# A change to a kernel

A Trainium2 kernel in raw Bass. Each change is traced through the code before it is run; then its result is given, and at the end why.

## The inputs

From the reference program:

~~~python
kernel_name = 'mk_dlrm_tower_d1_rec_r8_2dd2ba'
~~~

The reference program's inputs, by name, type and shape:

~~~text
dense_ctx: float32 [512, 16]
ids: int32 [512, 32]
tbl_0: float32 [1000, 16]
tbl_1: float32 [1250, 16]
tbl_2: float32 [125000, 16]
tbl_3: float32 [1000, 16]
tbl_4: float32 [1000, 16]
tbl_5: float32 [1000, 16]
tbl_6: float32 [1000, 16]
tbl_7: float32 [125000, 16]
tbl_8: float32 [1000, 16]
tbl_9: float32 [12500, 16]
tbl_10: float32 [12500, 16]
tbl_11: float32 [12500, 16]
tbl_12: float32 [1000, 16]
tbl_13: float32 [1000, 16]
tbl_14: float32 [1250, 16]
tbl_15: float32 [125000, 16]
tbl_16: float32 [1250, 16]
tbl_17: float32 [1250, 16]
tbl_18: float32 [1000, 16]
tbl_19: float32 [12500, 16]
tbl_20: float32 [125000, 16]
tbl_21: float32 [12500, 16]
tbl_22: float32 [1250, 16]
tbl_23: float32 [125000, 16]
tbl_24: float32 [125000, 16]
tbl_25: float32 [125000, 16]
tbl_26: float32 [1000, 16]
tbl_27: float32 [1000, 16]
tbl_28: float32 [1250, 16]
tbl_29: float32 [1000, 16]
tbl_30: float32 [1000, 16]
tbl_31: float32 [1250, 16]
W_top1: float32 [208, 512]
b_top1: float32 [512]
W_top2: float32 [512, 256]
b_top2: float32 [256]
W_top3: float32 [256, 1]
L0_rec_W0: float32 [32, 32, 64]
L0_rec_W1: float32 [32, 64, 64]
L0_rec_W2: float32 [32, 64, 64]
~~~

## The kernel

This version passes the check below. Parts that the changes do not touch are left out, as marked.

~~~python
from contextlib import ExitStack
import concourse.bass as bass
from concourse import mybir
B, M, D, K = 512, 32, 16, 64
P = 128
NCH = B // P
GRP = 512
PAIR = 2 * GRP
COLS = P * D
NT0 = M // 2 // 4 + 1
NQ = NT0 - 1
NT = M * K // P
# ... lines 13 to 25 stand in the diff
        self.x0, self.split, self.turn = x0, split, turn
# ... lines 27 to 33 stand in the diff
                if self.by_pool(ph, t):
# ... lines 35 to 41 stand in the diff
        return self.vector[ph, t] + (not self.by_pool(ph, t))
    def pool_after(self, ph, t):
# ... lines 44 to 80 stand in the diff
    ALU, ACT, AX = mybir.AluOpType, mybir.ActivationFunctionType, mybir.AxisListType
    ctx = ExitStack()
    with ctx:
        def sb(name, shape, dt=f32):
            return ctx.enter_context(nc.sbuf_tensor(name, shape, dt))
        def ps(name, shape, dt=f32):
            return ctx.enter_context(nc.psum_tensor(name, shape, dt))
        def sem(name):
            return ctx.enter_context(nc.semaphore(name))
        x0_dram = nc.dram_tensor("x0_dram", (NCH, 2, M, PAIR), f32, kind="Internal").ap()
        x0b = sb("x0b", [P, 2, NT, PAIR])
        w1_sb = sb("w1_sb", [P, NT, K])
        w2_sb = sb("w2_sb", [P, NT, K])
        w0_sb = sb("w0_sb", [P, NT0, K])
# ... lines 95 to 101 stand in the diff
        x0_t = sb("x0_t", [P, 2, COLS // P // 4 * K])
        ident_f = sb("ident_f", [P, P])
        x_pool = sb("x_pool", [P, 2, PAIR])
        z_v = sb("z_v", [P, RING_V, PAIR])
        z_g = sb("z_g", [P, RING_G, PAIR])
        z_a = sb("z_a", [P, RING_A, PAIR])
        x3 = sb("x3", [P, PAIR])
        features = sb("features", [P, 2, B])
        wt1_b = sb("wt1_b", [P, H1])
        b1_sb = sb("b1_sb", [P, H1 // P])
        b2_sb = sb("b2_sb", [P, H2 // P])
        raw = z_g[:, 0, 0:M * D].rearrange("p (q j d) -> p q j d", q=2, d=D)
        rows_first = z_a[:, 0, 0:M * D].rearrange("p (h j d) -> p h j d", h=2, d=D)
        base_sb = z_g[:, 1, 0:M].bitcast(i32)
        base_first_sb = z_g[:, 1, M:M + M // 2].bitcast(i32)
        early = x0b[:, 1, :, :].rearrange("p t c -> p (t c)")
        w0_all = early[0:M, 0:M * K]
        w0_all_t = early[0:M, M * K:2 * M * K]
# ... lines 120 to 125 stand in the diff
        wt3 = late[:, 4096:4098]
        h1 = late[:, 5120:5120 + H1 // P * B].rearrange("p (t c) -> p t c", c=B)
        h2 = late[:, 7168:7168 + H2 // P * B].rearrange("p (t c) -> p t c", c=B)
        y_sb = late[:, 8192:8192 + P]
        acc = ps("acc", [P, 2, GRP])
# ... lines 131 to 137 stand in the diff
        part0_done, rest1_done, part1_done = sem("part0_done"), sem("rest1_done"), sem("part1_done")
        split_done = sem("split_done")
        turn_done, parts_t_done = sem("turn_done"), sem("parts_t_done")
        x0_turned, x0_copied, ident_done = sem("x0_turned"), sem("x0_copied"), sem("ident_done")
        x0_stored = [sem(f"x0_stored_{p}") for p in range(2)]
        x0b_in = [[sem(f"x0b_in_{p}_{g}") for g in range(NG)] for p in range(2)]
        q_ready = sem("q_ready")
        z_v_made, z_g_made, z_a_made = sem("z_v_made"), sem("z_g_made"), sem("z_a_made")
        z_v_free, z_g_free, z_a_free = sem("z_v_free"), sem("z_g_free"), sem("z_a_free")
        x_ps_done = [sem(f"x_ps_done_{p}") for p in range(2)]
        acts_out = [sem(f"acts_out_{p}") for p in range(2)]
        acts_free = [sem(f"acts_free_{p}") for p in range(2)]
        gathered_first = [sem(f"gathered_first_{i}") for i in range(3)]
        ids_first_ready, ids_all_ready = sem("ids_first_ready"), sem("ids_all_ready")
        top_b_in = sem("top_b_in")
        shifted_a, shifted_v = sem("shifted_a"), sem("shifted_v")
        split_first = [sem(f"split_first_{p}") for p in range(2)]
        turn_first = [sem(f"turn_first_{p}") for p in range(2)]
        parts_t_a = [sem(f"parts_t_a_{p}") for p in range(2)]
# ... lines 157 to 168 stand in the diff
            return rows_first[p * K:(p + 1) * K, h, js, :].rearrange("p j d -> p d j")
        def layer0_z(n, first):
            return z_v[:, n % RING_V, :] if first else z_a[:, n % RING_A, :]
        def all_gathered(c):
            return 16 * M * c
        def steps_at(hooks, ph, t):
            for at, step in hooks:
                if at == (ph, t):
# ... lines 177 to 179 left out
        def _(sp):
            def load(c, p, g):
                for first, (lo, hi) in BANDS:
# ... lines 183 to 199 stand in the diff
                    .then_inc(ids_in, 16)
# ... lines 201 to 219 stand in the diff
            sp.wait_ge(y_done, 1)
            sp.dma_start(out.rearrange("(c b) o -> c (o b)", b=P), y_sb[0:P:P // NCH, :]).then_inc(y_out, 16)
# ... lines 222 to 277 stand in the diff
            act.dma_start(w0_sb[:, 0:NT0 - 1, :], w0_mh.rearrange("(t p) k -> p t k", p=P)).then_inc(w0_in, 16)
            act.dma_start(w0_add, w0_hm.rearrange("(t p) k -> p t k", p=P)).then_inc(w0_in, 16)
            act.dma_start(w0_all, w0.rearrange("m h k -> m (h k)")).then_inc(w0_in, 16)
            act.dma_start(w0_all_t, w0_t.rearrange("m h k -> m (h k)")).then_inc(w0_in, 16)
            act.dma_start(w0_twice, w0_diag).then_inc(w0_in, 16)
            for w_sb, w, loaded in ((w1_sb, w1, w1_in), (w2_sb, w2, w2_in)):
                for quarter, first in enumerate((NT, 0, 0, NT)):
                    half = w[first * K:(first + NT) * K, :].rearrange("(t q h) k -> q h t k", q=2, h=M)
                    act.dma_start(w_sb[quarter * M:(quarter + 1) * M, :, :], half[quarter % 2]).then_inc(loaded, 16)
            act.wait_ge(zero_done, 4)
            act.dma_start(wt1_b[0:K + D, :], w_top1[P:3 * K + D, :]).then_inc(top_b_in, 16)
            act.dma_start(features[K:K + D, 1, :], dense_t).then_inc(top_b_in, 16)
            act.dma_start(b1_sb[:, :], b_top1).then_inc(consts_in, 16)
            act.dma_start(b2_sb[:, :], b_top2).then_inc(consts_in, 16)
            def part0(lo=0, hi=M):
                act.activation(parts[:, :, 0, lo:hi], rows[:, lo:hi, :].rearrange("p m d -> p d m"),
                               ACT.Copy).then_inc(part0_done, 1)
            def part1(lo=0, hi=M):
                act.activation(parts[:, :, 1, lo:hi], rows[:, lo:hi, :].rearrange("p m d -> p d m"),
                               ACT.Copy).then_inc(part1_done, 1)
            def turn(c):
                act.wait_ge(turn_done, c)
                for p in range(2):
                    act.activation(parts_t[:, p * PAIR:(p + 1) * PAIR].rearrange("p (d b) -> p d b", b=K),
                                   turned.rearrange("p (d q b) -> p q d b", q=2, b=K)[:, p, :, :],
                                   ACT.Copy).then_inc(parts_t_done, 1)
            def store_first(p):
                act.wait_ge(x0_turned, p + 1)
                act.activation(x0_t[:, p, :].rearrange("p (h k b) -> p h k b", h=2, b=K),
                               x0_first_ps(p).rearrange("p (k h b) -> p h k b", k=2, b=K), ACT.Copy)\
                    .then_inc(x0_copied, 1)
                act.wait_ge(x0_copied, p + 1)
                for h in range(2):
                    act.dma_start(x0_dram[0, p, h * M // 2:(h + 1) * M // 2, :].rearrange("m (d n) -> (m d) n", n=P),
                                  x0_t[:, p, h * P:(h + 1) * P]).then_inc(x0_stored[p], 16)
            def store_x0(c):
                for p in range(2):
                    act.wait_ge(x0_stored[p], 16 * (c + 1))
                act.wait_ge(x0_turned, c + 2)
                act.activation(x0_t[:, :, :].rearrange("p q (k b) -> p q k b", b=K),
                               q_ps[:, 0:GRP].rearrange("p (k q b) -> p q k b", q=2, b=K), ACT.Copy)\
# ... lines 319 to 357 stand in the diff
                act.wait_ge(gathered_first[step], 16 * (hi - lo))
                act.activation(rows_first[mine, 0, js, :], raw[0:K, p, js, :], ACT.Copy).then_inc(shifted_a, 1)
                act.wait_ge(shifted_a, step + 1)
                act.wait_ge(shifted_v, step + 1)
                for k, made in ((0, part0_done), (1, part1_done)):
                    if k == 1:
                        act.wait_ge(rest1_done, step + 1)
                    for h in range(2):
                        last = act.activation(first_part(k, p, h, js), rest_first(p, h, js), ACT.Copy)
                    last.then_inc(made, 1)
            for i in range(2):
                first_parts(i, 0, *STEPS[i:i + 2])
                if i == 0:
                    store_first(0)
# ... lines 372 to 417 stand in the diff
                act.activation(h1[:, n, :], x_ps[:, n // 2, (n % 2) * GRP:(n % 2 + 1) * GRP], ACT.Relu,
                               bias=b1_sb[:, n:n + 1]).then_inc(mlp_act, 1)
            for n in range(H2 // P):
                act.wait_ge(mlp_mm, H1 // P + n + 1)
                act.activation(h2[:, n, :], q_ps[:, n * GRP:(n + 1) * GRP], ACT.Relu,
                               bias=b2_sb[:, n:n + 1]).then_inc(mlp_act, 1)
            act.wait_ge(mlp_mm, (H1 + H2) // P + 1)
            act.activation(y_sb, acc[:, 0, 0:P], ACT.Copy).then_inc(y_done, 1)
        @block.vector
        def _(dve):
            dve.wait_ge(ids_in, 48)
            dve.tensor_tensor(ids_first[:, :, :], ids_first[:, :, :],
                              base_first_sb.rearrange("p (o j) -> p o j", o=1).to_broadcast([P, 2, M // 2]),
# ... lines 431 to 436 stand in the diff
            dve.memset(features[K:P, 1, :], 0.0).then_inc(zero_done, 1)
            dve.wait_ge(ids_all_in, 32)
            dve.tensor_tensor(ids_all[:, :, :], ids_all[:, :, :],
                              base_sb.rearrange("p (o f) -> p o f", o=1).to_broadcast([P, NCH, M]),
                              ALU.add).then_inc(ids_all_ready, 1)
            for p in range(2):
                dve.sem_inc(acts_free[p], 1)
# ... lines 444 to 458 left out
            dve.sem_inc(w0_ready, 1)
# ... lines 460 to 469 left out
            def sums(layer, p, c):
                n = 3 * c + layer
# ... lines 472 to 479 stand in the diff
                def shift():
                    dve.wait_ge(gathered_first[step], 16 * (hi - lo))
                    dve.tensor_copy(rows_first[mine, 1, js, :], raw[K:P, p, js, :]).then_inc(shifted_v, 1)
                def rest1():
                    dve.wait_ge(part0_done, step + 1)
                    for h in range(2):
                        last = dve.tensor_tensor(rows_first[mine, h, js, :], rows_first[mine, h, js, :],
                                                 first_part(0, p, h, js).rearrange("p d j -> p j d"), ALU.subtract)
                    last.then_inc(rest1_done, 1)
                def rest2():
                    dve.wait_ge(part1_done, step + 1)
                    for h in range(2):
                        last = dve.tensor_tensor(first_part(2, p, h, js), rest_first(p, h, js),
                                                 first_part(1, p, h, js), ALU.subtract)
                    if hi == M // 2:
                        last.then_inc(split_first[p], 1)
                return [shift, rest1, rest2]
            def half_x(layer, p):
                for half in range(2):
                    made = dve.tensor_scalar(x_ps[half * K:(half + 1) * K, p, GRP:PAIR], acc[K:P, p, :], 0.0,
# ... lines 500 to 506 stand in the diff
                else:
                    hooks.append((SUM_BEFORE, lambda: sums(2, 1, c - 1)))
                if not last:
                    hooks += [(count.split[0], lambda: split1(c + 4)),
                              (count.split[1], lambda: split2(c + 4).then_inc(split_done, 1))]
                for ph in count.phases:
                    layer, p = ph
                    for t in range(NT):
                        steps_at(hooks, ph, t)
                        if count.by_pool(ph, t):
                            continue
# ... lines 518 to 529 stand in the diff
                for step in first_rests(i, 0, *STEPS[i:i + 2]):
# ... lines 531 to 542 stand in the diff
            pe.wait_ge(consts_in, 48)
            pe.wait_ge(zero_done, 2)
            ident = spread_sb[:, NT0, :]
            pe.sem_inc(z_v_free, RING_V)
            pe.sem_inc(z_g_free, RING_G)
            pe.sem_inc(z_a_free, RING_A)
            def turn_parts(c):
                pe.wait_ge(split_done, c)
                pe.wait_ge(x0_copied, c + 2)
                for d in range(D):
                    last = pe.transpose(turned[:, d * P:(d + 1) * P],
                                        parts[:, d, :, :].rearrange("p k m -> p (k m)"), ident)
                last.then_inc(turn_done, 1)
# ... lines 556 to 561 stand in the diff
                    last = pe.transpose(turned[:, col:col + K], parts[mine, d, :, :].rearrange("p k m -> p (k m)"),
                                        ident[mine, mine])
                    if d == D - 1 or p == 0 and d == D // 2 - 1:
                        last.then_inc(turn_first[p], 1)
            def spread_to(dst, j, p):
                for n in range(2):
                    cols = slice(p * PAIR + n * GRP, p * PAIR + (n + 1) * GRP)
                    last = pe.matmul(dst[:, n * GRP:(n + 1) * GRP], spread_sb[:, j, :], parts_t[:, cols],
                                     start=True, stop=True)
                return last
            def turn_x0_first(p):
# ... lines 573 to 575 left out
                for k in range(2):
                    last = pe.transpose(x0_first_ps(p)[:, k * P:(k + 1) * P],
                                        raw[:, p, :, :].rearrange("p j d -> p (j d)")[:, k:2 * P:2], ident_f[:, :])
                last.then_inc(x0_turned, 1)
            def turn_x0(c):
                pe.wait_ge(gathered, all_gathered(c))
                for k in range(4):
# ... lines 583 to 588 stand in the diff
                                     start=start, stop=stop)
                return last
            def layer0_steps(c, p):
                def first():
                    if p == 0:
# ... lines 594 to 600 stand in the diff
                    pe.wait_ge(acts_out[p], 3 * c + 1 if p else 3 * c)
                def tile(t):
                    n = p * NT0 + t
                    pe.wait_ge(z_a_made, c * AN + n + 1)
                    if t + 2 < NT0:
# ... lines 606 to 614 stand in the diff
                    hooks += zip(count.l0_pair0, layer0_steps(c + 1, 0))
                for ph in count.phases:
                    layer, p = ph
                    w = (w1_sb, w2_sb)[layer - 1]
# ... lines 619 to 632 stand in the diff
            for _ in range(WARM):
                pe.matmul(acc[:, 0, 0:P], ident, ident, start=True, stop=True)
            turn_x0_first(0)
# ... lines 636 to 655 stand in the diff
            pe.wait_ge(top_b_in, 32)
            for p in range(2):
                pe.wait_ge(acts_free[p], 3 * NCH)
            for n in range(H1 // P):
                pe.matmul(hidden1(n), wt1_a[:, n * P:(n + 1) * P], features[:, 0, :], start=True, stop=False)
            for cols in (slice(0, B - P), slice(B - P, B)):
                if cols.stop == B:
                    for p in range(2):
                        pe.wait_ge(acts_free[p], 3 * NCH + 1)
                for n in range(H1 // P):
                    last = pe.matmul(hidden1(n)[:, cols], wt1_b[:, n * P:(n + 1) * P], features[:, 1, cols],
                                     start=False, stop=cols.stop == B)
                    if cols.stop == B:
                        last.then_inc(mlp_mm, 1)
            for t in range(H1 // P):
                pe.wait_ge(mlp_act, t + 1)
                for n in range(H2 // P):
                    last = pe.matmul(q_ps[:, n * GRP:(n + 1) * GRP], wt2[:, t, n * P:(n + 1) * P], h1[:, t, :],
                                     start=(t == 0), stop=(t == H1 // P - 1))
                    if t == H1 // P - 1:
                        last.then_inc(mlp_mm, 1)
            pe.wait_ge(acts_out[0], 3 * NCH)
            for t in range(H2 // P):
                pe.wait_ge(mlp_act, H1 // P + t + 1)
                for c in range(NCH):
                    last = pe.matmul(acc[c * P // NCH:c * P // NCH + 1, 0, 0:P], wt3[:, t:t + 1],
                                     h2[:, t, c * P:(c + 1) * P], start=(t == 0), stop=(t == H2 // P - 1))
            last.then_inc(mlp_mm, 1)
def kernel(**inputs):
# ... lines 685 to 690 left out
    def give(name, a):
        a = np.ascontiguousarray(a)
        arrays[name] = a
        return nc.dram_tensor(name, a.shape, mybir.dt.from_np(a.dtype), kind="ExternalInput").ap()
# ... lines 695 to 703 left out
    args = [
# ... lines 705 to 722 left out
        nc.dram_tensor("y", (B, 1), mybir.dt.float32, kind="ExternalOutput").ap(),
# ... lines 724 to 727 left out
~~~

## The check

Each version is built for the chip and then run in the instruction-level simulator with its race detector on. The run must end, and the outputs must be finite and agree with the reference within bounds. A version can fail by a data race, a semaphore race, a deadlock, NaN or inf, wrong values, a read of memory that it has not written, or a refusal by the build. The simulator fills memory that was never written with NaN and refuses most reads of bytes that still belong to an earlier tile.

## Change 1, to the kernel above

~~~diff
--- before.py
+++ after.py
@@ -13,13 +13,13 @@
 TG = 2
 BANDS = ((0, (M, P - M)), (NT, (0, M)), (NT, (P - M, P)))
 NG = NT // TG
-AHEAD = 2
+SPREAD_V = 6
 H1, H2 = 512, 256
 RING_V = 5
 RING_G = 2
 RING_A = 2
 class Plan:
-    def __init__(self, phases, pool_tiles, gathers, l0_pair1, x0, split, turn, l0_pair0, sums):
+    def __init__(self, before, phases, pool_tiles, gathers, l0_pair1, x0, split, turn, l0_pair0, sums):
         self.phases, self.pool_tiles = phases, pool_tiles
         self.gathers = gathers
         self.l0_pair1 = l0_pair1
@@ -27,7 +27,7 @@
         self.l0_pair0 = l0_pair0
         self.sums = sums
         self.vector, self.pool = {}, {}
-        v = g = 0
+        v, g = before.ends if before else (0, 0)
         for ph in phases:
             for t in range(NT):
                 self.vector[ph, t], self.pool[ph, t] = v, g
@@ -35,7 +35,8 @@
                     g += 1
                 else:
                     v += 1
-        self.vector_total, self.pool_total = v, g
+            assert not self.by_pool(ph, NT - 1)
+        self.ends = v, g
     def by_pool(self, ph, t):
         return t in self.pool_tiles[ph]
     def vector_after(self, ph, t):
@@ -44,37 +45,40 @@
         return self.pool[ph, t] + self.by_pool(ph, t)
 SHARED = [(0, 0), (1, 0), (1, 1)]
 WARM = 28
+GATHERS_FIRST = M
 STEPS = (0, 11, M // 2)
-GATHERS_BEFORE = (8, 7)
-BODY = Plan(phases=[(1, 0), (1, 1), (2, 0), (2, 1)],
-            pool_tiles={(1, 0): (10, 13), (1, 1): (4, 7, 10, 11), (2, 0): (0, 2, 6, 9, 11, 13), (2, 1): (7, 13)},
-            gathers={(1, 0): (11, 5), (1, 1): (1, 0, 0, 0), (2, 0): (0, 0, 0, 0, 0, 0)},
-            l0_pair1=[((1, 0), 1), ((1, 0), 2), ((1, 0), 2), ((1, 0), 7), ((1, 0), 8), ((1, 0), 8)],
-            x0=((1, 1), 4), split=[((1, 1), 13), ((1, 1), 15)], turn=((2, 0), 4),
-            l0_pair0=[((2, 1), 2), ((2, 1), 4), ((2, 1), 4), ((2, 1), 6), ((2, 1), 7), ((2, 1), 9)],
-            sums={((1, 0), 6): (0, 0), ((1, 1), 1): (0, 1), ((1, 1), 10): (1, 0), ((2, 0), 8): (1, 1), ((2, 1), 7): (2, 0)})
-FIRST = Plan(phases=[(1, 0), (2, 0), (1, 1), (2, 1)],
-             pool_tiles={(1, 0): (11,), (2, 0): (6, 9, 12, 14), (1, 1): (1, 2, 5, 7, 10, 12, 13), (2, 1): (7, 13)},
-             gathers={(1, 0): (0,), (2, 0): (10, 5, 2, 0), (1, 1): (0, 0, 0, 0, 0, 0, 0)},
-             l0_pair1=[((1, 0), 8), ((1, 0), 9), ((1, 0), 10), ((1, 0), 10), ((2, 0), 0), ((2, 0), 0)],
-             x0=((2, 0), 14), split=[((1, 1), 0), ((1, 1), 1)], turn=((1, 1), 2),
-             l0_pair0=[((1, 1), 12), ((1, 1), 14), ((2, 1), 0), ((2, 1), 0), ((2, 1), 4), ((2, 1), 4)],
-             sums={((1, 0), 8): (0, 0), ((2, 0), 9): (0, 1), ((2, 0), 4): (1, 0), ((2, 1), 11): (1, 1), ((1, 1), 4): (2, 0)})
-PAIR1_SPLIT, PAIR1_X0, PAIR1_TURN = [((1, 0), 2), ((1, 0), 3), ((1, 0), 4)], ((1, 0), 2), ((1, 0), 5)
-LAST = Plan(phases=[(1, 0), (1, 1), (2, 0), (2, 1)],
+FIRST = Plan(None, phases=[(1, 0), (2, 0), (1, 1), (2, 1)],
+             pool_tiles={(1, 0): (), (2, 0): (), (1, 1): (3, 5, 8, 10, 13), (2, 1): (2, 4, 7, 9, 12)},
+             gathers={(1, 1): (0, 0, 0, 0, 0), (2, 1): (0, 0, 0, 0, 0)},
+             l0_pair1=[((2, 0), 5), ((2, 0), 6), ((2, 0), 7), ((2, 0), 9), ((2, 0), 11), ((2, 0), 13)],
+             x0=((1, 1), 1), split=[((1, 1), 3), ((1, 1), 6)], turn=((1, 1), 9),
+             l0_pair0=[((2, 1), 0), ((2, 1), 0), ((2, 1), 0), ((2, 1), 3), ((2, 1), 5), ((2, 1), 7)],
+             sums={((2, 0), 0): (0, 0), ((2, 0), 8): (1, 0), ((1, 1), 2): (0, 1), ((1, 1), 4): (2, 0), ((2, 1), 6): (1, 1)})
+SPREAD_LATER = [(i, ((1, 0), i // 2 - 2)) for i in range(6, 2 * (NT - SPREAD_V))]
+PAIR1_X0, PAIR1_SPLIT, PAIR1_TURN = ((1, 0), 4), [((1, 0), 8), ((1, 0), 15), ((2, 0), 1)], ((2, 0), 3)
+SECOND = Plan(FIRST, phases=[(1, 0), (1, 1), (2, 0), (2, 1)],
+              pool_tiles={(1, 0): (7, 13), (1, 1): (6, 12), (2, 0): (1, 3, 6, 8, 11, 13), (2, 1): (3, 8, 13)},
+              gathers={(1, 0): (14, 5), (1, 1): (8, 5), (2, 0): (0, 0, 0, 0, 0, 0), (2, 1): (6, 6, 6)},
+              l0_pair1=[((1, 0), 1), ((1, 0), 2), ((1, 0), 2), ((1, 0), 7), ((1, 0), 8), ((1, 0), 8)],
+              x0=((2, 0), 0), split=[((2, 0), 3), ((2, 0), 6)], turn=((2, 0), 9),
+              l0_pair0=[((2, 1), 2), ((2, 1), 4), ((2, 1), 4), ((2, 1), 6), ((2, 1), 7), ((2, 1), 9)],
+              sums={((1, 0), 6): (0, 0), ((1, 1), 1): (0, 1), ((1, 1), 10): (1, 0), ((2, 0), 10): (1, 1), ((2, 1), 7): (2, 0)})
+THIRD = Plan(SECOND, phases=[(1, 0), (1, 1), (2, 0), (2, 1)],
+             pool_tiles={(1, 0): (10, 13), (1, 1): (4, 7, 10, 13), (2, 0): (1, 4, 6, 9, 11, 13), (2, 1): (4, 7, 10, 13)},
+             gathers={(1, 0): (9, 5), (1, 1): (0, 0, 0, 0), (2, 0): (0, 0, 0, 0, 0, 0), (2, 1): (0, 0, 0, 0)},
+             l0_pair1=[((1, 0), 1), ((1, 0), 2), ((1, 0), 2), ((1, 0), 7), ((1, 0), 8), ((1, 0), 8)],
+             x0=((1, 1), 15), split=[((2, 0), 3), ((2, 0), 6)], turn=((2, 0), 9),
+             l0_pair0=[((2, 1), 2), ((2, 1), 4), ((2, 1), 4), ((2, 1), 6), ((2, 1), 7), ((2, 1), 9)],
+             sums={((1, 0), 6): (0, 0), ((1, 1), 1): (0, 1), ((1, 1), 10): (1, 0), ((2, 0), 8): (1, 1), ((2, 1), 7): (2, 0)})
+LAST = Plan(THIRD, phases=[(1, 0), (1, 1), (2, 0), (2, 1)],
             pool_tiles={(1, 0): (4, 7, 12), (1, 1): (2, 5, 8, 11), (2, 0): (2, 3, 8, 11, 12), (2, 1): (3, 6, 10, 13, 14)},
-            gathers=None,
+            gathers={},
             l0_pair1=[((1, 0), 1), ((1, 0), 3), ((1, 0), 4), ((1, 0), 5), ((1, 0), 9), ((1, 0), 10)],
             x0=None, split=[], turn=None, l0_pair0=[],
             sums={((1, 0), 6): (0, 0), ((1, 1), 3): (0, 1), ((1, 1), 8): (1, 0), ((2, 0), 15): (1, 1), ((2, 1), 11): (2, 0)})
+PLANS = [FIRST, SECOND, THIRD, LAST]
 SUM_BEFORE = ((1, 0), 4)
-VN, GN = BODY.vector_total, BODY.pool_total
 AN = 2 * NT0
-assert VN % RING_V == 0 and GN % RING_G == 0 and AN % RING_A == 0
-assert (FIRST.vector_total, FIRST.pool_total) == (VN, GN)
-assert FIRST.phases[3] == BODY.phases[3] and FIRST.pool_tiles[2, 1] == BODY.pool_tiles[2, 1]
-assert sum(sum(g) for g in FIRST.gathers.values()) == sum(sum(g) for g in BODY.gathers.values()) \
-    == M - sum(GATHERS_BEFORE)
 def cin_tower(nc, ids, table, base, base_first, spread, w0, w0_t, w0_diag, w0_mh, w0_hm, w1, w2, w_top1, b_top1,
               w_top2, b_top2, w_top3, dense_t, out):
     f32, bf16, i32 = mybir.dt.float32, mybir.dt.bfloat16, mybir.dt.int32
@@ -95,7 +99,6 @@
         spread_sb = sb("spread_sb", [P, NT0 + 1, P], bf16)
         ids_all = sb("ids_all", [P, NCH, M], i32)
         ids_first = sb("ids_first", [P, 2, M // 2], i32)
-        ids_sb = sb("ids_sb", [P, M], i32)
         rows = sb("rows", [P, M, D])
         parts = sb("parts", [P, D, 4, M], bf16)
         parts_t = sb("parts_t", [P, COLS], bf16)
@@ -120,6 +123,7 @@
         w0_sum = early[0:M, 2 * M * K:2 * M * K + K]
         w0_twice = early[0:M, 2 * M * K + K:2 * M * K + 2 * K]
         w0_add = early[:, 2 * M * K + 2 * K:2 * M * K + 2 * K + (NT0 - 1) * K].rearrange("p (t k) -> p t k", k=K)
+        select = x0b[:, 1, NT - TG, :].bitcast(bf16).rearrange("p (t j) -> p t j", j=P)
         late = x0b[:, 0, :, :].rearrange("p t c -> p (t c)")
         wt1_a = late[:, 0:H1]
         wt2 = late[:, 3072:4096].rearrange("p (t n) -> p t n", n=H2)
@@ -131,7 +135,7 @@
         x_ps = ps("x_ps", [P, 2, PAIR])
         q_ps = ps("q_ps", [P, PAIR])
         turned = q_ps[:, :].bitcast(bf16)
-        ids_in, ids_all_in, ids_ready = sem("ids_in"), sem("ids_all_in"), sem("ids_ready")
+        ids_in, ids_all_in = sem("ids_in"), sem("ids_all_in")
         consts_in, w0_in, w1_in, w2_in, top_in = (sem(n) for n in ("consts_in", "w0_in", "w1_in", "w2_in", "top_in"))
         zero_done, w0_step, w0_ready = sem("zero_done"), sem("w0_step"), sem("w0_ready")
         gathered = sem("gathered")
@@ -157,12 +161,19 @@
         parts_t_first = sem("parts_t_first")
         x_ps_half = sem("x_ps_half")
         mlp_mm, mlp_act, y_done, y_out = sem("mlp_mm"), sem("mlp_act"), sem("y_done"), sem("y_out")
-        sp_step, pool_step = sem("sp_step"), sem("pool_step")
+        select_done, x0b_spread_v, x0b_spread_a = sem("select_done"), sem("x0b_spread_v"), sem("x0b_spread_a")
         def q_buffer(pair, j):
             return q_ps[:, :] if j % 2 == 1 else x_ps[:, pair, :]
-        first_q = [x_ps[:, 0, :], q_ps[:, :], x_ps[:, 1, :], x_ps[:, 0, :], q_ps[:, :]]
+        first_q = [x_ps[:, 0, :], q_ps[:, :], x_ps[:, 0, :], q_ps[:, :], x_ps[:, 0, :]]
         def x0_first_ps(p):
-            return acc[:, 1, 0:2 * P] if p == 0 else q_ps[:, 0:2 * P]
+            return acc[:, 1, 0:2 * P]
+        def first_tile(i, by_act):
+            t, half = divmod(2 * SPREAD_V * by_act + i, 2)
+            cols = slice(half * GRP, (half + 1) * GRP)
+            made = slice(i % 2 * GRP, (i % 2 + 1) * GRP)
+            return t, half, x0b[:, 0, t, cols], q_ps[:, made] if by_act else x_ps[:, 1, made]
+        def x0b_loaded(c):
+            return 16 * len(BANDS) * (c + 1)
         def first_part(k, p, h, js):
             return parts[p * K:(p + 1) * K, :, k, h * M // 2 + js.start:h * M // 2 + js.stop]
         def rest_first(p, h, js):
@@ -183,17 +194,6 @@
                     src = x0_dram[c, p, first + TG * g:first + TG * (g + 1), :].rearrange("(o m) n -> o (m n)", o=1)
                     sp.dma_start(x0b[lo:hi, p, TG * g:TG * (g + 1), :].rearrange("p t n -> p (t n)"),
                                  src.to_broadcast([hi - lo, TG * PAIR])).then_inc(x0b_in[p][g], 16)
-            def x0_round_trip(c):
-                for p in range(2):
-                    sp.wait_ge(x0_stored[p], 16 * (c + 2))
-                    sp.sem_inc(sp_step, 1)
-                    for g in range(NG):
-                        at = (2, p), TG * g + TG - 1
-                        sp.wait_ge(z_v_made, (c - 1) * VN + max(FIRST.vector_after(*at), BODY.vector_after(*at)))
-                        sp.sem_inc(sp_step, 1)
-                        sp.wait_ge(z_g_made, (c - 1) * GN + max(FIRST.pool_after(*at), BODY.pool_after(*at)))
-                        sp.sem_inc(sp_step, 1)
-                        load(c, p, g)
             for h in range(2):
                 sp.dma_start(ids_first[h * K:(h + 1) * K, :, :],
                              ids[0:P, h * M // 2:(h + 1) * M // 2].rearrange("(q b) j -> b q j", q=2))\
@@ -201,19 +201,25 @@
             sp.dma_start(base_first_sb, base_first).then_inc(ids_in, 16)
             sp.dma_start(ids_all[:, :, :], ids.rearrange("(c p) f -> p c f", p=P)).then_inc(ids_all_in, 16)
             sp.dma_start(base_sb, base).then_inc(ids_all_in, 16)
-            sp.wait_ge(x0_stored[0], 32)
-            for i in range(2 * NG):
-                p, g = divmod(i, NG)
-                if i == NG:
-                    sp.wait_ge(x0_stored[1], 32)
-                    sp.wait_ge(w0_ready, 1)
-                if i >= AHEAD:
-                    sp.wait_ge(x0b_in[(i - AHEAD) // NG][(i - AHEAD) % NG], 16 * len(BANDS))
-                load(0, p, g)
-            with sp.Fori(0, NCH - 1) as c:
-                x0_round_trip(c + 1)
-            sp.wait_ge(z_v_made, (NCH - 1) * VN + LAST.vector_after((2, 0), NT - 1))
-            sp.wait_ge(z_g_made, (NCH - 1) * GN + LAST.pool_after((2, 0), NT - 1))
+            sp.wait_ge(w0_ready, 1)
+            sp.wait_ge(x0_stored[1], 32)
+            for g in range(NG):
+                if g == NG - 1:
+                    sp.wait_ge(x0b_spread_v, 2 * SPREAD_V)
+                    sp.wait_ge(x0b_spread_a, 2 * (NT - SPREAD_V))
+                load(0, 1, g)
+            for c in range(1, NCH):
+                used = PLANS[c - 1]
+                for p in range(2):
+                    sp.wait_ge(x0_stored[p], 16 * (c + 2))
+                    for g in range(NG):
+                        at = (2, p), TG * g + TG - 1
+                        sp.wait_ge(z_v_made, used.vector_after(*at))
+                        if used.pool_after(*at):
+                            sp.wait_ge(z_g_made, used.pool_after(*at))
+                        load(c, p, g)
+            sp.wait_ge(z_v_made, LAST.vector_after((2, 0), NT - 1))
+            sp.wait_ge(z_g_made, LAST.pool_after((2, 0), NT - 1))
             sp.dma_start(wt1_a, w_top1[0:P, :]).then_inc(top_in, 16)
             sp.dma_start(wt2, w_top2.rearrange("(t p) n -> p t n", p=P)).then_inc(top_in, 16)
             sp.dma_start(wt3, w_top3).then_inc(top_in, 16)
@@ -222,56 +228,42 @@
             sp.wait_ge(y_out, 16)
         @block.gpsimd
         def _(pool):
-            def start_gathers(c):
-                if isinstance(c, int):
-                    pool.wait_ge(ids_all_ready, 1)
-                else:
-                    pool.wait_ge(gathered, all_gathered(c - 1))
-                pool.tensor_copy(ids_sb[:, :], ids_all[:, bass.ds(c, 1), :].rearrange("p c f -> p (c f)"))\
-                    .then_inc(ids_ready, 1)
-                pool.wait_ge(ids_ready, c)
-                pool.sem_inc(pool_step, 1)
-                if not isinstance(c, int):
+            def gather(c, f):
+                if f == 0 and c > 1:
                     pool.wait_ge(split_done, c - 1)
-                    pool.sem_inc(pool_step, 1)
-            def gather(f):
                 pool.indirect_dma_start(rows[:, f, :], None, table,
-                                        bass.IndirectOffsetOnAxis(ids_sb[:, f:f + 1], 0)).then_inc(gathered, 16)
-            def phase(ph, c, count, field, gathers=None):
+                                        bass.IndirectOffsetOnAxis(ids_all[:, c, f:f + 1], 0)).then_inc(gathered, 16)
+            def phase(ph, c, gathered_so_far):
                 layer, p = ph
-                for n, t in enumerate(count.pool_tiles[ph]):
-                    for _ in range(gathers[n] if gathers else 0):
-                        gather(field)
-                        field += 1
+                plan = PLANS[c]
+                for n, t in enumerate(plan.pool_tiles[ph]):
+                    for _ in range(plan.gathers[ph][n] if plan.gathers else 0):
+                        if gathered_so_far < (NCH - 1) * M:
+                            gather(1 + gathered_so_far // M, gathered_so_far % M)
+                            gathered_so_far += 1
                     if n == 0:
                         pool.wait_ge(acts_out[p], 3 * c + layer + p)
-                    pool.wait_ge(x0b_in[p][t // TG], 16 * len(BANDS) * (c + 1))
-                    k = count.pool[ph, t]
-                    pool.wait_ge(z_g_free, c * GN + k + 1)
+                    pool.wait_ge(x0b_in[p][t // TG], x0b_loaded(c))
+                    k = plan.pool[ph, t]
+                    pool.wait_ge(z_g_free, k + 1)
                     pool.tensor_tensor(z_g[:, k % RING_G, :], x_pool[:, p, :], x0b[:, p, t, :],
                                        ALU.mult).then_inc(z_g_made, 1)
-                return field
-            def from_layer1(c, count, field):
-                for ph in count.phases[:3]:
-                    field = phase(ph, c, count, field, count.gathers and count.gathers[ph])
+                return gathered_so_far
             pool.wait_ge(ids_first_ready, 1)
             for p in range(2):
                 for j in range(M // 2):
                     pool.indirect_dma_start(raw[:, p, j, :], None, table,
                                             bass.IndirectOffsetOnAxis(ids_first[:, p, j:j + 1], 0))\
                         .then_inc(gathered_first[2 if p else int(j >= STEPS[1])], 16)
-            start_gathers(1)
-            for f in range(sum(GATHERS_BEFORE)):
-                gather(f)
+            pool.wait_ge(ids_all_ready, 1)
+            for f in range(GATHERS_FIRST):
+                gather(1, f)
             pool.wait_ge(split_first[1], 1)
-            from_layer1(0, FIRST, sum(GATHERS_BEFORE))
-            with pool.Fori(1, NCH - 1) as c:
-                start_gathers(c + 1)
-                field = phase((2, 1), c - 1, BODY, 0, GATHERS_BEFORE)
-                from_layer1(c, BODY, field)
-            phase((2, 1), NCH - 2, BODY, 0)
-            from_layer1(NCH - 1, LAST, 0)
-            phase((2, 1), NCH - 1, LAST, 0)
+            so_far = GATHERS_FIRST
+            for c in range(NCH):
+                for ph in PLANS[c].phases:
+                    so_far = phase(ph, c, so_far)
+            assert so_far == (NCH - 1) * M
         @block.scalar
         def _(act):
             act.dma_start(spread_sb[:, :, :], spread.rearrange("t k p -> k t p")).then_inc(consts_in, 16)
@@ -319,39 +311,47 @@
                     .then_inc(x0_copied, 1)
                 act.wait_ge(x0_copied, c + 2)
                 for p in range(2):
-                    act.dma_start(x0_dram[bass.ds(c, 1), p, :, :].rearrange("c m (d n) -> (c m d) n", n=4 * K),
+                    act.dma_start(x0_dram[c, p, :, :].rearrange("m (d n) -> (m d) n", n=4 * K),
                                   x0_t[:, p, :]).then_inc(x0_stored[p], 16)
             def squares(c, p, tiles=range(NT0)):
-                first = isinstance(c, int) and (c, p) == (0, 0)
+                first = (c, p) == (0, 0)
                 for t in tiles:
                     n = p * NT0 + t
                     if not first:
                         act.wait_ge(z_a_free, c * AN + n + 1)
                     act.wait_ge(q_ready, (c * 2 + p) * NT0 + t + 1)
                     act.activation(layer0_z(n, first), first_q[t] if first else q_buffer(p, t), ACT.Square).then_inc(z_a_made, 1)
-            def evict(layer, p, c, count=None):
+            def relu(dst, p, half, groups=(0, 1)):
+                for grp in groups:
+                    last = act.activation(dst[half * K:(half + 1) * K, grp * GRP:(grp + 1) * GRP],
+                                          acc[grp * K:(grp + 1) * K, p, :], ACT.Relu)
+                return last
+            def evict_x(layer, p, c):
                 if layer == 0:
                     act.wait_ge(z_a_free, RING_A + c * AN + (p + 1) * NT0)
                 else:
-                    act.wait_ge(z_v_free, RING_V + c * VN + count.vector_after((layer, p), NT - 1))
-                def relu(dst, half, groups=(0, 1)):
-                    for grp in groups:
-                        last = act.activation(dst[half * K:(half + 1) * K, grp * GRP:(grp + 1) * GRP],
-                                              acc[grp * K:(grp + 1) * K, p, :], ACT.Relu)
-                    return last
-                if isinstance(c, int) and c == 0 and (layer, p) in SHARED:
-                    relu(x_ps[:, p, :], 0, [0])
-                    relu(x_ps[:, p, :], 1, [0]).then_inc(x_ps_done[p], 1)
+                    act.wait_ge(z_v_free, RING_V + PLANS[c].vector_after((layer, p), NT - 1))
+                if layer == 2:
+                    act.wait_ge(acts_free[p], 3 * c + layer + 1)
+                    relu(x3, p, p).then_inc(acts_out[p], 1)
+                else:
+                    shared = c == 0 and (layer, p) in SHARED
+                    relu(x_ps[:, p, :], p, 0, [0] if shared else (0, 1))
+                    relu(x_ps[:, p, :], p, 1, [0] if shared else (0, 1)).then_inc(x_ps_done[p], 1)
+            def copy_x(layer, p, c):
+                if c == 0 and (layer, p) in SHARED:
                     act.wait_ge(x_ps_half, SHARED.index((layer, p)) + 1)
-                elif layer < 2:
-                    relu(x_ps[:, p, :], 0)
-                    relu(x_ps[:, p, :], 1).then_inc(x_ps_done[p], 1)
                 act.wait_ge(acts_free[p], 3 * c + layer + 1)
+                relu(x_pool[:, p, :], p, 0)
+                relu(x_pool[:, p, :], p, 1).then_inc(acts_out[p], 1)
+            def evict(layer, p, c):
+                evict_x(layer, p, c)
                 if layer < 2:
-                    relu(x_pool[:, p, :], 0)
-                    relu(x_pool[:, p, :], 1).then_inc(acts_out[p], 1)
-                else:
-                    relu(x3, p).then_inc(acts_out[p], 1)
+                    copy_x(layer, p, c)
+            def copy_first(i):
+                t, half, dst, src = first_tile(i, True)
+                act.wait_ge(x0b_spread_a, i + 1)
+                act.activation(dst, src, ACT.Copy).then_inc(x0b_in[0][t // TG], 12)
             act.sem_inc(acts_out[1], 1)
             def first_parts(step, p, lo, hi):
                 mine, js = slice(p * K, (p + 1) * K), slice(lo, hi)
@@ -372,46 +372,51 @@
             act.wait_ge(turn_first[0], 1)
             act.activation(parts_t[:, 0:GRP], turned[:, 0:GRP], ACT.Copy).then_inc(parts_t_a[0], 1)
             squares(0, 0)
-            evict(0, 0, 0)
-            store_first(1)
+            for i in range(2):
+                copy_first(i)
+            evict_x(0, 0, 0)
+            act.sem_inc(acts_out[0], 1)
+            for i in range(2, 2 * (NT - SPREAD_V)):
+                if i == 12:
+                    store_first(1)
+                copy_first(i)
             first_parts(2, 1, 0, M // 2)
-            act.wait_ge(turn_first[1], 1)
-            act.activation(parts_t[:, PAIR:COLS], turned[:, 0:PAIR], ACT.Copy).then_inc(parts_t_a[1], 1)
             def next_split(c):
                 act.wait_ge(gathered, all_gathered(c + 1))
                 part0()
                 act.wait_ge(rest1_done, c + 4)
                 part1()
-            def chunk(c, count, last):
+            def chunk(c):
+                last = c == NCH - 1
                 squares(c, 1)
                 evict(0, 1, c)
-                evict(1, 0, c, count)
+                evict(1, 0, c)
+                evict(1, 1, c)
                 if not last:
                     store_x0(c + 1)
                     next_split(c)
-                evict(1, 1, c, count)
-                if not last:
                     turn(c + 1)
-                evict(2, 0, c, count)
+                evict(2, 0, c)
                 if not last:
                     squares(c + 1, 0)
                     evict(0, 0, c + 1)
-                evict(2, 1, c, count)
+                evict(2, 1, c)
+            act.wait_ge(acts_free[0], 2)
+            evict(1, 0, 0)
+            act.wait_ge(turn_first[1], 1)
+            act.activation(parts_t[:, PAIR:COLS], turned[:, 0:PAIR], ACT.Copy).then_inc(parts_t_a[1], 1)
             squares(0, 1)
-            evict(1, 0, 0, FIRST)
             evict(0, 1, 0)
+            evict(2, 0, 0)
             store_x0(1)
             next_split(0)
-            evict(2, 0, 0, FIRST)
             turn(1)
-            squares(1, 0, range(3))
-            evict(1, 1, 0, FIRST)
-            squares(1, 0, range(3, NT0))
+            evict(1, 1, 0)
+            squares(1, 0)
             evict(0, 0, 1)
-            evict(2, 1, 0, FIRST)
-            with act.Fori(1, NCH - 1) as c:
-                chunk(c, BODY, False)
-            chunk(NCH - 1, LAST, True)
+            evict(2, 1, 0)
+            for c in range(1, NCH):
+                chunk(c)
             act.wait_ge(consts_in, 48)
             for n in range(H1 // P):
                 act.wait_ge(mlp_mm, n + 1)
@@ -431,6 +436,10 @@
                               ALU.add).then_inc(ids_first_ready, 1)
             dve.wait_ge(consts_in, 16)
             dve.tensor_copy(ident_f[:, :], spread_sb[:, NT0, :]).then_inc(ident_done, 1)
+            fields = spread_sb[:, NQ, 0:M].rearrange("p (t o) -> p t o", o=1)
+            dve.tensor_copy(select[:, :, M:P - M], fields[:, 0:NT, :].to_broadcast([P, NT, P - 2 * M]))
+            dve.tensor_copy(select[:, :, 0:M], fields[:, NT:M, :].to_broadcast([P, NT, M]))
+            dve.tensor_copy(select[:, :, P - M:P], fields[:, NT:M, :].to_broadcast([P, NT, M])).then_inc(select_done, 1)
             dve.memset(parts[:, :, 3, :], 0.0).then_inc(zero_done, 1)
             dve.memset(w0_sb[:, NQ, :], 0.0).then_inc(zero_done, 1)
             dve.memset(wt1_b[K:P, :], 0.0).then_inc(zero_done, 1)
@@ -472,8 +481,11 @@
                 dve.wait_ge(acts_out[p], n + 1 + p)
                 half = slice(K, P) if layer == 1 else slice(0, K)
                 src = x3[p * K:(p + 1) * K, :] if layer == 2 else x_pool[half, p, :]
+                if (c, layer, p) == (0, 0, 0):
+                    dve.wait_ge(x_ps_done[p], 1)
+                    src = x_ps[half, p, :]
                 src = src.rearrange("p (d b) -> p b d", b=K)
-                dst = features[half, layer // 2, bass.ds(c * P + p * K, K)]
+                dst = features[half, layer // 2, c * P + p * K:c * P + (p + 1) * K]
                 dve.tensor_reduce(dst, src, AX.X, ALU.add).then_inc(acts_free[p], 1)
             def first_rests(step, p, lo, hi):
                 mine, js = slice(p * K, (p + 1) * K), slice(lo, hi)
@@ -500,7 +512,8 @@
                                              None, ALU.max)
                 made.then_inc(x_ps_half, 1)
                 dve.wait_ge(x_ps_half, SHARED.index((layer, p)) + 1)
-            def chunk(c, count, first, last):
+            def chunk(c):
+                count, first, last = PLANS[c], c == 0, c == NCH - 1
                 hooks = [(at, lambda lp=lp: sums(*lp, c)) for at, lp in count.sums.items()]
                 if first:
                     hooks += zip(PAIR1_SPLIT, first_rests(2, 1, 0, M // 2))
@@ -518,12 +531,14 @@
                         k = count.vector[ph, t]
                         if t == 0 and first and (layer - 1, p) in SHARED[1:]:
                             dve.wait_ge(z_v_free, RING_V + count.vector_after((layer - 1, p), NT - 1))
+                            if (layer, p) == (2, 0):
+                                dve.wait_ge(acts_free[p], 2)
                             half_x(layer - 1, p)
                         if t == 0:
                             dve.wait_ge(x_ps_done[p], 2 * c + layer)
                         if count.vector[ph, TG * (t // TG)] == k:
-                            dve.wait_ge(x0b_in[p][t // TG], 16 * len(BANDS) * (c + 1))
-                        dve.wait_ge(z_v_free, c * VN + k + 1)
+                            dve.wait_ge(x0b_in[p][t // TG], x0b_loaded(c))
+                        dve.wait_ge(z_v_free, k + 1)
                         dve.tensor_tensor(z_v[:, k % RING_V, :], x_ps[:, p, :], x0b[:, p, t, :],
                                           ALU.mult).then_inc(z_v_made, 1)
             for i in range(2):
@@ -531,12 +546,14 @@
                     step()
             dve.wait_ge(turn_first[0], 2)
             dve.tensor_copy(parts_t[:, GRP:PAIR], turned[:, PAIR:PAIR + GRP]).then_inc(parts_t_first, 1)
+            for i in range(2 * SPREAD_V):
+                t, half, dst, src = first_tile(i, False)
+                dve.wait_ge(x0b_spread_v, i + 1)
+                dve.tensor_copy(dst, src).then_inc(x0b_in[0][t // TG], 12)
             dve.wait_ge(z_a_free, RING_A + NT0)
             half_x(0, 0)
-            chunk(0, FIRST, True, False)
-            with dve.Fori(1, NCH - 1) as c:
-                chunk(c, BODY, False, False)
-            chunk(NCH - 1, LAST, False, True)
+            for c in range(NCH):
+                chunk(c)
             sums(2, 1, NCH - 1)
         @block.tensor
         def _(pe):
@@ -556,6 +573,8 @@
             def turn_first_pair(p):
                 mine = slice(p * K, (p + 1) * K)
                 pe.wait_ge(split_first[p], 1)
+                if p:
+                    pe.wait_ge(x0b_in[0][NG - 1], x0b_loaded(0))
                 pe.wait_ge(x0_copied, p + 1)
                 for d in range(D):
                     col = d * K + (PAIR - GRP) * (p == 0 and d >= D // 2)
@@ -583,6 +602,13 @@
                     last = pe.transpose(q_ps[:, k * P:(k + 1) * P], rows[:, :, :].rearrange("p m d -> p (m d)")[:, k:GRP:4],
                                         ident_f[:, :])
                 last.then_inc(x0_turned, 1)
+            def spread_first(i, by_act):
+                t, half, dst, made = first_tile(i, by_act)
+                if i >= 2:
+                    before, before_half = first_tile(i - 2, by_act)[:2]
+                    pe.wait_ge(x0b_in[0][before // TG], 12 * (2 * (before % TG) + before_half + 1))
+                pe.matmul(made, select[:, t, :], parts_t[:, half * GRP:(half + 1) * GRP], start=True, stop=True)\
+                    .then_inc(x0b_spread_a if by_act else x0b_spread_v, 1)
             def multiply(w, z, p, start, stop):
                 for grp in range(2):
                     last = pe.matmul(acc[grp * K:(grp + 1) * K, p, :], w, z[:, grp * GRP:(grp + 1) * GRP],
@@ -594,7 +620,7 @@
                         pe.wait_ge(parts_t_done, 2 * c)
                     else:
                         pe.wait_ge(z_a_made, c * AN + NT0)
-                        if isinstance(c, int) and c == 0:
+                        if c == 0:
                             pe.wait_ge(parts_t_a[1], 1)
                     for j in range(2):
                         spread_to(q_buffer(p, j), j, p).then_inc(q_ready, 1)
@@ -606,9 +632,11 @@
                         spread_to(q_buffer(p, t + 2), t + 2, p).then_inc(q_ready, 1)
                     multiply(w0_sb[:, t, :], layer0_z(n, False), p, t == 0, t == NT0 - 1).then_inc(z_a_free, 1)
                 return [first] + [lambda t=t: tile(t) for t in range(NT0)]
-            def chunk(c, count, last):
+            def chunk(c):
+                count, last = PLANS[c], c == NCH - 1
                 hooks = list(zip(count.l0_pair1, layer0_steps(c, 1)))
-                if count is FIRST:
+                if c == 0:
+                    hooks += [(at, lambda i=i: spread_first(i, True)) for i, at in SPREAD_LATER]
                     hooks += [(PAIR1_X0, lambda: turn_x0_first(1)), (PAIR1_TURN, lambda: turn_first_pair(1))]
                 if not last:
                     hooks += [(count.x0, lambda: turn_x0(c + 1)), (count.turn, lambda: turn_parts(c + 1))]
@@ -619,14 +647,18 @@
                     for t in range(NT):
                         steps_at(hooks, ph, t)
                         if t == 0:
-                            pe.wait_ge(acts_out[p], 3 * c + layer + p)
+                            if (c, layer, p) == (0, 1, 0):
+                                pe.wait_ge(x_ps_done[p], 1)
+                                pe.wait_ge(x_ps_half, 1)
+                            else:
+                                pe.wait_ge(acts_out[p], 3 * c + layer + p)
                         if count.by_pool(ph, t):
                             k = count.pool[ph, t]
-                            pe.wait_ge(z_g_made, c * GN + k + 1)
+                            pe.wait_ge(z_g_made, k + 1)
                             z, used = z_g[:, k % RING_G, :], z_g_free
                         else:
                             k = count.vector[ph, t]
-                            pe.wait_ge(z_v_made, c * VN + k + 1)
+                            pe.wait_ge(z_v_made, k + 1)
                             z, used = z_v[:, k % RING_V, :], z_v_free
                         multiply(w[:, t, :], z, p, t == 0, t == NT - 1).then_inc(used, 1)
             pe.wait_ge(gathered_first[0], 16 * STEPS[1])
@@ -636,20 +668,28 @@
             turn_first_pair(0)
             pe.wait_ge(parts_t_a[0], 1)
             pe.wait_ge(parts_t_first, 1)
-            for j in range(3):
+            for j in range(2):
                 spread_to(first_q[j], j, 0).then_inc(q_ready, 1)
+            pe.wait_ge(select_done, 1)
             pe.wait_ge(w0_ready, 1)
             for t in range(NT0):
                 pe.wait_ge(z_a_made, t + 1)
-                if t + 3 < NT0:
-                    spread_to(first_q[t + 3], t + 3, 0).then_inc(q_ready, 1)
+                if t + 2 < NT0:
+                    spread_to(first_q[t + 2], t + 2, 0).then_inc(q_ready, 1)
                 multiply(w0_sb[:, t, :], layer0_z(t, True), 0, t == 0, t == NT0 - 1).then_inc(z_a_free, 1)
+                if t == NT0 - 1:
+                    for i in range(2):
+                        spread_first(i, True)
+                for i in range(2 * t, 2 * t + 2):
+                    spread_first(i, False)
+            for i in range(2 * NT0, 2 * SPREAD_V):
+                spread_first(i, False)
+            for i in range(2, 6):
+                spread_first(i, True)
             pe.wait_ge(w1_in, 64)
             pe.wait_ge(w2_in, 64)
-            chunk(0, FIRST, False)
-            with pe.Fori(1, NCH - 1) as c:
-                chunk(c, BODY, False)
-            chunk(NCH - 1, LAST, True)
+            for c in range(NCH):
+                chunk(c)
             def hidden1(n):
                 return x_ps[:, n // 2, (n % 2) * GRP:(n % 2 + 1) * GRP]
             pe.wait_ge(top_in, 48)
~~~

### Trace

1. Hunks in order.
   - `SPREAD_V = 6` replaces `AHEAD`. Plans chain their counts (`before.ends`), and four plans replace FIRST/BODY/LAST.
   - `ids_sb` is removed. `select` is laid over `x0b[:, 1, 14, :]`. Semaphores `select_done`, `x0b_spread_v` and `x0b_spread_a` are added.
   - `first_q` drops `x_ps[:, 1]`. `x0_first_ps` is always `acc[:, 1, 0:256]`.
   - SP loads only pair 1 for chunk 0, then runs an unrolled loop. Pool gathers straight from `ids_all`.
   - ACT gets `evict_x`, `copy_x`, `copy_first` and a new order. DVE builds `select`, copies 12 half tiles and changes one sum's source.
   - PE gets `spread_first`, `SPREAD_LATER` and moved turns.

2. Sizes: M=32, K=64, NT=16, NT0=5, NG=8, PAIR=1024. `select` is 1024 fp32 = 2048 bf16 = 16*128, at flat columns 14336..15359 of pair 1. The `early` weights end at 2*2048+128+256 = 4480. There is no overlap. The last-group load rewrites tiles 14 and 15, but first waits `x0b_spread_v >= 12` and `x0b_spread_a >= 20`. PE issues 10+2 = 12 of the first and 2+4+14 = 20 of the second, so both waits are met exactly.

3. Do the selected values match what the DMA used to put in `x0b`? BANDS puts field t on partitions 32..95 and field 16+t on 0..31 and 96..127. The three copies into `select` write the same bands from `spread_sb[:, NQ, 0:M]`. Columns are d*64+b in both `parts_t` and `x0_dram`. Summing three bf16 parts in fp32 PSUM restores x0 closely. The host contents of `spread` are left out, so one-hot columns in slot NQ cannot be confirmed. The diagonal weights in `w0_sb[:, NQ]` are consistent with them.

4. Counting on `x0b_in[0][g]`: two tiles, two halves, 12 each, gives 48 = `x0b_loaded(0)`. DVE owns tiles 0..5 (groups 0..2) and ACT owns 6..15 (groups 3..7), so no group mixes engines. For i=2 PE waits 12; i=5 needs copy 3, value 48; i=6 needs copy 4, group+1, value 12. Later DMA adds reach 96. Can a chunk 1 load meet an old PE wait? The load of group 0 needs `z_v_made` 18, which requires `z_v_free` 18, so 13 tiles consumed, past hook t=7. The wait on group 7 at (2,0),3 precedes the 27 consumed tiles that load 7 needs. The Trainium skill advises a dedicated DMA semaphore, zero at first DMA use. Here it is 48 at that point, though every DMA waiter in chunk 1 asks for the full 96. An engine increment of 12 is unusual too, and the printed text shows no refusal of it.

5. PSUM banks before the chunk. `spread_first(i, False)` alternates the banks of `x_ps[:, 1]`, now free of `first_q`; each rewrite waits for copy i-2. The ACT stream uses `q_ps`, started after `z_a_made >= 5`, so squares 1 and 3 have read it. `first_q[2]` and `[4]` reuse `x_ps[:, 0]` after `z_a_made` 1 and 3, and `[3]` reuses `q_ps` after 2. ACT and DVE then read different quadrants of `acc[:, 0]` and write different banks of `x_ps[:, 0]`.

6. PE (1,0) t=0 restarts `acc[:, 0]`. Its `acts_out` wait is gone, but `x_ps_done[0] >= 1` covers ACT's two reads and `x_ps_half >= 1` covers DVE's. `sem_inc(acts_out[0])` publishes no `x_pool`; FIRST has no Pool tile in (1,0) or (2,0). `sums(0,0)` reads `x_ps` after `x_ps_done[0]`, and DVE wrote the other half itself with a wait. Rewriting `x_ps` waits `acts_free[0] >= 2` on both ACT and DVE, where 1 initial + 1 sum = 2.

7. Could ACT's order around `store_first(1)` deadlock? At i=12 ACT needs `x0_turned` 2. PE at (1,0),4 issues spreads 12 and 13, needing copies 10 and 11 (already done), then `turn_x0_first(1)`. ACT proceeds. PE reaches spread 19 at t=7 with copy 17. `acc[:, 1]` was read by `store_first(0)` before PE's `x0_copied >= 1`, and pair 1 layer 0 rewrites it after `x0_copied >= 2`. ACT `first_parts(2)` meets DVE shift at (1,0),8, rest1 at 15 and rest2 at (2,0),1. DVE's (2,0),0 needs ACT's `evict(1,0,0)`, which needs only the sum DVE has just made. PE's turn at (2,0),3 follows.

8. Reuse by pair 1: `turned` in `q_ps` waits `x0b_in[0][7] >= 48`, so ACT's copies are finished. `x_ps[:, 1]` is rewritten at (2,0),5. DVE copies are ordered because products of tiles 0..5 waited on groups 0..2 and PE waited `z_v_made`.

9. Remaining FIRST. `evict(0,1,0)` follows tile 4 at (2,0),13. `evict(2,0,0)` wants `acts_free[0] >= 3`, given at (2,0),8. `turn_x0(1)` at (1,1),1 feeds store, split1 at 3, split2 at 6 and turn at 9. At (2,1),0 PE wants `z_a_made` 11 and 12. ACT first does `evict(1,1,0)`, waiting `x_ps_half` 3 from DVE at (2,1),0, which depends only on finished PE work. No cycle closes.

10. Gathers: 32, then SECOND 19+13, then 18 in (2,1) plus 14 in THIRD, total 96. Chunk 2 gathers wait `split_done` 1 and chunk 3 waits 2, after rows were turned and split. SECOND's `x0` at (2,0),0 needs 1024, all issued by (1,1) tile 12. THIRD's at (1,1),15 needs 1536, issued by (1,0) tile 13. Empty tuples never index missing `gathers` keys.

11. Later chunks: ACT does both layer 1 evictions before `store_x0`. `evict(1,1,1)` needs `acts_free[1]` 5: 1 + 3 + the sum at (1,1),1. PE's pair 0 start at (2,1),2 needs `acts_out[0]` 6, from `evict(2,0,1)` after the turn at (2,0),9. The assertion keeps each phase's last tile on vector, so `z_v_free` also covers Pool's reads of `x_pool`. SP waits on the preceding plan's (2,p) counts, which include Pool whenever nonzero.

12. `raw` lies in `z_g` slot 0. Pool's first product waits `split_first[1]` and `acts_out[1] >= 2`. The latter follows ACT's read of the turned result, so PE's late read of `raw` is ordered.

13. Weighing: no certain fault is met. The riskiest access is PE's `select` read against the DMA over tile 14, closed by the two waits of 12 and 20. Residual risk lies in mixed engine and DMA increments on `x0b_in[0]` and in the unseen `spread`. The forecast is a pass.

Verdict before the run: it passes the check (chance of passing: 82 in 100).

### Result

The version passed the check.

## Why change 1 passed

A near version failed with a data race:

~~~text
RaceCondition: Single-core race (core 0)
WRITE(x_ps) without proper synchronization with prior op READ(x_ps) which is DVE instruction #62, but this WRITE is only synchronized with DVE instructions through #61.
Prior Instruction I-1488 : DVE TensorReduce wait:S[x_ps_done_0]>=1 out=[dt.float32@features_set:[[1024, 64], [1, 64]]] in=[dt.float32@x_ps_set:[[2048, 64], [1, 64], [64, 16]]] op=AluOpType.add axis=AxisListType.X  update:S[acts_free_0]++1
[cut]
~~~

From that version to this one:

~~~diff
--- before.py
+++ after.py
@@ -532,4 +532,6 @@
                         if t == 0 and first and (layer - 1, p) in SHARED[1:]:
                             dve.wait_ge(z_v_free, RING_V + count.vector_after((layer - 1, p), NT - 1))
+                            if (layer, p) == (2, 0):
+                                dve.wait_ge(acts_free[p], 2)
                             half_x(layer - 1, p)
                         if t == 0:
~~~

The narrowest place is `x_ps[:, 0, :]` in chunk 0. The change makes `sums(0, 0, 0)` read it (`src = x_ps[half, p, :]`) instead of `x_pool`. That hook sits at `((2, 0), 0)`, and `steps_at` runs it just before `half_x(1, 0)`, which writes columns 512 to 1023 of the same buffer. The reduce reads partitions 0 to 63 over all 1024 columns, so the two overlap.

`dve.wait_ge(z_v_free, 21)` covers the products, not the reduce. The reduce signals `acts_free[0]`: 1 initial increment plus 1 from this sum makes 2. `dve.wait_ge(acts_free[p], 2)` therefore holds `half_x` until the read is over, and `act.wait_ge(acts_free[0], 2)` does the same for ACT's half.

The near version lacks only the DVE wait. Its message names the `TensorReduce` behind `S[x_ps_done_0]>=1`, DVE #62, as the prior read, with the write synchronized only through #61. The writer is cut off; it is likely DVE's `half_x`, since ACT keeps its own wait. The deciding rule comes from the message: the checker does not take queue order between two DVE instructions as completion. The Trainium skill's VectorE page measures stale read-after-write without a semaphore, but does not settle this write-after-read on the chip (not run).

The trace in hindsight. The forecast was right. Step 6 decided it: the rewrite of `x_ps` waits `acts_free[0] >= 2` on both engines, and 1 + 1 = 2.

Step 7 is false in saying `evict(1,0,0)` "needs only the sum DVE has just made". `evict_x` also waits `z_v_free` at 5 + 16 = 21, and `copy_x` waits `x_ps_half` 2. The first is met by PE finishing (1,0), the second by DVE's `half_x(1, 0)`, so no cycle closes.

Two doubts are settled for this check: the increments of 12 on `x0b_in[0]` shared with DMA, and the one-hot columns of `spread`. Step 3 rested on that left-out input.

To carry over. When a reduction is moved to read a buffer that the same engine rewrites next, check that a wait that covers the reduction, or an explicit drain, comes before the rewrite; where the wait is on the semaphore the reduction itself increments, as here, count its initial increments. Waits for the buffer's other readers do not cover the new one when those readers come before it.
